# A change to a kernel

A Trainium2 kernel in raw Bass. Each change is traced through the code before it is run; then its result is given, and at the end why.

## The inputs

From the reference program:

~~~python
kernel_name = 'mk_vit_tower_d1_tok_img512_r4_93eed6'
~~~

The reference program's inputs, by name, type and shape:

~~~text
x: float32 [16, 3, 96, 96]
L0_tok_w: float32 [128, 768]
L0_tok_b: float32 [128]
L0_attn_w_q_u: float32 [128, 512]
L0_attn_w_k_u: float32 [128, 512]
L0_attn_w_v_u: float32 [128, 512]
L0_attn_w_q_c: float32 [128, 512]
L0_attn_w_k_c: float32 [128, 512]
L0_attn_w_v_c: float32 [128, 512]
L0_attn_w_out: float32 [512, 128]
L0_ffn_Wg: float32 [128, 8]
L0_ffn_W1: float32 [8, 128, 512]
L0_ffn_b1: float32 [8, 512]
L0_ffn_W2: float32 [8, 512, 128]
L0_ffn_b2: float32 [8, 128]
~~~

## The kernel

This version passes the check below. Parts that the changes do not touch are left out, as marked.

~~~python
from contextlib import ExitStack
import concourse.bass as bass
from concourse import mybir
P = 128
F32 = mybir.dt.float32
F32R = mybir.dt.float32r
ALU = mybir.AluOpType
ACT = mybir.ActivationFunctionType
AX_X = mybir.AxisListType.X
EPS = 1e-5
NEG = -1e30
QU, KU, VU, QC, KC, VC = range(6)
def vit_layer(nc, patches, tok_w, consts, small, w_qkv, w_out, w1, w2, out, dims):
    B, S, D, HEADS, DH, E, DFF, KP = (dims[k] for k in ("B", "S", "D", "HEADS", "DH", "E", "DFF", "KP"))
    T = B * S
    HT = T // 2
    CH = HEADS * DH // P
    CF = DFF // P
# ... lines 19 to 25 stand in the diff
    NT = T // TT
    NCH = E * CF
    SCALE = float(DH) ** -0.5
    assert D == P and DH == 64 and S <= 64 and WIDE <= 512 and HT <= 512 and NT * TT == T and CF == 4
    with ExitStack() as ctx:
        def sb(name, shape, dt=F32):
            return ctx.enter_context(nc.sbuf_tensor(name, shape, dt))
        def sem(name):
            return ctx.enter_context(nc.semaphore(name))
        ps = ctx.enter_context(nc.psum_tensor("ps", [P, 8, 512], F32))
        patch_sb = sb("patch_sb", [P, KP, T])
        tok_w_sb = sb("tok_w_sb", [P, KP, D])
        const_sb = sb("const_sb", [P, 2 * P + 3 * S])
        small_sb = sb("small_sb", [P, 1 + 2 * E + E * CF])
        center = const_sb[:, 0:P]
        ident = const_sb[:, P:2 * P]
# ... lines 42 to 44 left out
        b1_sb = small_sb[:, 1 + 2 * E:1 + 2 * E + E * CF]
        w_qkv_sb = sb("w_qkv_sb", [P, 6, CH * P])
        w_qkv_hi = sb("w_qkv_hi", [P, 6, CH * P], F32R)
        w_qkv_lo = sb("w_qkv_lo", [P, 6, CH * P], F32R)
        w_out_sb = sb("w_out_sb", [P, CH, D])
# ... lines 50 to 54 left out
        masks = sb("masks", [P, 3, BLK, S])
        gate_mask, look_mask, causal_mask = (masks[0:ROWS, k].rearrange("p n s -> p (n s)") for k in range(3))
        h0 = sb("h0", [P, 2, HT])
        h1 = sb("h1", [P, 2, HT])
        sq = sb("sq", [P, 2, HT])
        xc = sb("xc", [P, 2, HT])
        sd = sb("sd", [P, NT])
# ... lines 62 to 81 stand in the diff
        row_inv = sb("row_inv", [P, 2 * BLK])
        o_t = sb("o_t", [P, CH, T])
        g_max = sb("g_max", [P, NT])
        g_shift = sb("g_shift", [P, NT, E])
        g_exp = sb("g_exp", [P, NT, E])
        g_sum = sb("g_sum", [P, NT])
        g_inv = sb("g_inv", [P, NT])
        g_prob = sb("g_prob", [P, NT, E])
        g_top = sb("g_top", [P, NT, 8])
        g_two = sb("g_two", [P, NT])
        g_twoi = sb("g_twoi", [P, NT])
        g_pn = sb("g_pn", [P, 2, NT])
        g_p0i = sb("g_p0i", [P, NT])
# ... lines 95 to 113 stand in the diff
        tokw_in, const_in, small_in = sem("tokw_in"), sem("const_in"), sem("small_in")
        patch_in = [sem(f"patch_in{k}") for k in range(KP)]
        qkv_in = [sem(f"qkv_in{k}") for k in range(6)]
        wout_in, w1_in, w2_in = sem("wout_in"), sem("w1_in"), sem("w2_in")
        stored = sem("stored")
        psum_clear, fills, masks_ready, xpads_ready = sem("psum_clear"), sem("fills"), sem("masks_ready"), sem("xpads_ready")
        qkv_hi_ready, qkv_split = sem("qkv_hi_ready"), sem("qkv_split")
        emb_done, res_ready = sem("emb_done"), sem("res_ready")
        cen_done, xc_ready, sq_ready, var_done, sd_ready, rstd_ready, ndiag_ready, norm_mm, xn_ready = (
# ... lines 123 to 133 stand in the diff
        pt_done, pt_ready, pv_done, o_ready = sem("pt_done"), sem("pt_ready"), sem("pv_done"), sem("o_ready")
        proj_done = sem("proj_done")
        route_mm, route_step, route_exp, diag_ready, share_mm = (
            sem("route_mm"), sem("route_step"), sem("route_exp"), sem("diag_ready"), sem("share_mm"))
        xs_ready, xshi_ready, xs_split, ratio_ready = sem("xs_ready"), sem("xshi_ready"), sem("xs_split"), sem("ratio_ready")
        w1hi_ready, w1_split, w2hi_ready, w2_split = sem("w1hi_ready"), sem("w1_split"), sem("w2hi_ready"), sem("w2_split")
        up_done, down_done, zb_ready, ga_ready, gb_ready, hid_ready, hhi_ready, hid_split = (
            sem("up_done"), sem("down_done"), sem("zb_ready"), sem("ga_ready"), sem("gb_ready"),
            sem("hid_ready"), sem("hhi_ready"), sem("hid_split"))
        b2s_ready, b2_ready, y_ready = sem("b2s_ready"), sem("b2_ready"), sem("y_ready")
        def pair(b, n):
            return ps[:, b:b + 2, 0:n]
        emb_ps, cen_ps, norm_ps = pair(0, HT), pair(2, HT), pair(6, HT)
        var_ps = ps[0:TT, 4:6, 0:NT // 2]
        gate_ps, look_ps, sc_ps = pair(2, WIDE), pair(4, WIDE), pair(6, WIDE)
        su_ps, pt_ps, o_ps = gate_ps, look_ps, sc_ps
        attn_ps = pair(0, HT)
# ... lines 151 to 156 stand in the diff
            return pe.matmul(dst, w, x_lo, start=False, stop=last)
        block = ctx.enter_context(nc.Block())
        @block.tensor
        def _(pe):
            def layer_norm(k):
                res = h0 if k == 0 else h1
                if k == 0:
# ... lines 164 to 168 left out
                for half in range(2):
                    pe.wait_ge(sq_ready, 2 * k + half + 1)
                    for n in range(NT // 2):
                        mm = pe.matmul(var_ps[:, half, n:n + 1], sq[:, half, n * TT:(n + 1) * TT], mean_w[:, 0:1],
                                       start=True, stop=True)
                    mm.then_inc(var_done, 1)
# ... lines 175 to 177 left out
            def spread(dst, k, half):
                tiles = slice(half * NT // 2, (half + 1) * NT // 2)
                return pe.matmul(dst[:, half], ones[0:TT, :], diag[0:TT, k, tiles].rearrange("p n t -> p (n t)"),
                                 start=True, stop=True)
            pe.wait_ge(tokw_in, 16)
            for k in range(KP):
                pe.wait_ge(patch_in[k], 16)
                for half in range(2):
                    mm = pe.matmul(emb_ps[:, half], tok_w_sb[:, k], patch_sb[:, k, half * HT:(half + 1) * HT],
# ... lines 187 to 297 stand in the diff
                mm = pe.matmul(route_ps[:, n], xn2[:, n * TT:(n + 1) * TT], w_gate, start=True, stop=True)
            mm.then_inc(route_mm, 1)
            for k, dst in enumerate((share_ps, ratio_ps)):
                pe.wait_ge(diag_ready, k + 1)
                for half in range(2):
                    mm = spread(dst, k, half)
                mm.then_inc(share_mm, 1)
            def up(e, c):
                n = e * CF + c
                slot, at = c // 2, slice((c % 2) * P, (c % 2 + 1) * P)
                pe.wait_ge(w1_split, 2 * e + slot + 1)
                if not (isinstance(n, int) and n < 2):
                    pe.wait_ge(zb_ready, n - 1)
                for half in range(2):
                    mm = split_mm(pe, up_ps[c % 2][:, half], w1_hi[:, slot, at], w1_lo[:, slot, at],
                                  xs_hi[:, half], xs_lo[:, half])
                mm.then_inc(up_done, 1)
            def down(e, c):
                n = e * CF + c
                slot, at = c // 2, slice((c % 2) * P, (c % 2 + 1) * P)
                first, last = isinstance(n, int) and n == 0, isinstance(n, int) and n == NCH - 1
                pe.wait_ge(w2_split, 2 * e + slot + 1)
                pe.wait_ge(hid_split, n + 1)
                for half in range(2):
                    mm = split_mm(pe, down_ps[:, half], w2_hi[:, slot, at], w2_lo[:, slot, at],
                                  hid_hi[:, c % 2, half], hid_lo[:, c % 2, half], first=first, last=last)
                mm.then_inc(down_done, 1)
            pe.wait_ge(xs_split, 1)
            for c in range(CF):
                up(0, c)
            pe.wait_ge(ratio_ready, 1)
            for c in range(CF):
                up(1, c)
                down(0, c)
            with pe.Fori(1, E - 1) as e:
                for c in range(CF):
                    up(e + 1, c)
                    down(e, c)
            for c in range(CF):
# ... lines 337 to 342 stand in the diff
                nc.scalar.activation(h0[:, half], emb_ps[:, half], ACT.Identity, bias=tok_b).then_inc(res_ready, 1)
            def layer_norm(k):
                for half in range(2):
                    act.wait_ge(cen_done, 2 * k + half + 1)
                    nc.scalar.copy(xc[:, half], cen_ps[:, half]).then_inc(xc_ready, 1)
                act.wait_ge(var_done, 2 * k + 2)
                nc.scalar.activation(sd[0:TT, :].rearrange("p (h n) -> p h n", h=2), var_ps, ACT.Sqrt,
                                     bias=eps[0:TT]).then_inc(sd_ready, 1)
# ... lines 351 to 406 stand in the diff
                    act.wait_ge(hid_ready, n - 1)
                act.nop(nofuse=True)
                nc.scalar.activation(gb[:, s], zb[:, s], ACT.Gelu, bias=b1_sb[:, bass.ds(n, 1)]).then_inc(gb_ready, 1)
            def high_part(n, s):
                act.wait_ge(hid_ready, n + 1)
# ... lines 412 to 443 stand in the diff
                .then_inc(masks_ready, 1)
            dve.wait_ge(small_in, 16)
            nc.vector.reduce_sum(b2_sum[:], b2_sb, AX_X).then_inc(b2s_ready, 1)
            dve.wait_ge(b2s_ready, 1)
            nc.vector.tensor_scalar(b2_twice[:], b2_sum[:], 2.0, None, ALU.mult).then_inc(b2_ready, 1)
            def layer_norm(k, dst):
                for half in range(2):
                    dve.wait_ge(xc_ready, 2 * k + half + 1)
                    nc.vector.tensor_tensor(sq[:, half], xc[:, half], xc[:, half], ALU.mult).then_inc(sq_ready, 1)
                dve.wait_ge(sd_ready, k + 1)
                nc.vector.reciprocal(rstd[0:TT, :], sd[0:TT, :]).then_inc(rstd_ready, 1)
                dve.wait_ge(rstd_ready, k + 1)
                for half in range(2):
                    spread_out(0, rstd, half).then_inc(ndiag_ready, 1)
                for half in range(2):
# ... lines 459 to 464 stand in the diff
                return nc.vector.tensor_tensor(
# ... lines 466 to 533 stand in the diff
            layer_norm(1, xn2)
            steps = 0
            def done(ins):
                nonlocal steps
                steps += 1
                ins.then_inc(route_step, 1)
                dve.wait_ge(route_step, steps)
            def over_experts(v):
                return v[0:TT].rearrange("p (n o) -> p n o", o=1).broadcast_to([TT, NT, E])
            dve.wait_ge(route_mm, 1)
            done(nc.vector.tensor_reduce(g_max[0:TT], route_ps, AX_X, ALU.max))
            done(nc.vector.tensor_tensor(g_shift[0:TT], route_ps, over_experts(g_max), ALU.subtract))
            dve.wait_ge(route_exp, 1)
            done(nc.vector.tensor_reduce(g_sum[0:TT], g_exp[0:TT], AX_X, ALU.add))
            done(nc.vector.reciprocal(g_inv[0:TT], g_sum[0:TT]))
            done(nc.vector.tensor_tensor(g_prob[0:TT], g_exp[0:TT], over_experts(g_inv), ALU.mult))
# ... lines 550 to 552 left out
            done(nc.vector.tensor_tensor(g_two[0:TT], g_top[0:TT, :, 0], g_top[0:TT, :, 1], ALU.add))
            done(nc.vector.reciprocal(g_twoi[0:TT], g_two[0:TT]))
            for k in range(2):
                done(nc.vector.tensor_tensor(g_pn[0:TT, k], g_top[0:TT, :, k], g_twoi[0:TT], ALU.mult))
# ... lines 557 to 560 left out
            done(nc.vector.tensor_tensor(g_ratio[0:TT], g_pn[0:TT, 1], g_p0i[0:TT], ALU.mult))
# ... lines 562 to 565 left out
            nc.vector.tensor_tensor(xs[:], xn2[:].rearrange("p (h t) -> p h t", h=2), share_ps, ALU.mult)\
                .then_inc(xs_ready, 1)
            dve.wait_ge(xs_ready, 1)
            nc.vector.tensor_copy(xs_hi[:], xs[:]).then_inc(xshi_ready, 1)
            dve.wait_ge(xshi_ready, 1)
            nc.vector.tensor_tensor(xs_lo[:], xs[:], xs_hi[:].bitcast(F32), ALU.subtract).then_inc(xs_split, 1)
            dve.wait_ge(share_mm, 2)
            nc.vector.tensor_copy(ratio[:], ratio_ps).then_inc(ratio_ready, 1)
            dve.wait_ge(ratio_ready, 1)
            def second_share(n, s):
                dve.wait_ge(ga_ready, n + 1)
# ... lines 577 to 603 stand in the diff
            dve.wait_ge(down_done, NCH)
            for half in range(2):
                nc.vector.scalar_tensor_tensor(y[:, half], down_ps[:, half], b2_twice[:, 0:1], h1[:, half],
                                               ALU.add, ALU.add).then_inc(y_ready, 1)
        @block.gpsimd
        def _(pool):
            for m in range(6):
                pool.wait_ge(qkv_in[m], 16)
                nc.gpsimd.tensor_scalar(w_qkv_hi[:, m], w_qkv_sb[:, m], 1.0, 0.0, ALU.mult, ALU.add)\
                    .then_inc(qkv_hi_ready, 1)
                pool.wait_ge(qkv_hi_ready, m + 1)
                nc.gpsimd.tensor_tensor(w_qkv_lo[:, m], w_qkv_sb[:, m], w_qkv_hi[:, m].bitcast(F32), ALU.subtract)\
                    .then_inc(qkv_split, 1)
            def split_w1(e, slot):
                h = 2 * e + slot
                src = w1_sb[:, bass.ds(h * 2 * P, 2 * P)]
                if not (isinstance(h, int) and h < 2):
                    pool.wait_ge(up_done, 2 * h - 2)
                nc.gpsimd.tensor_copy(w1_hi[:, slot], src).then_inc(w1hi_ready, 1)
                pool.wait_ge(w1hi_ready, h + 1)
                pool.nop(nofuse=True)
                nc.gpsimd.tensor_tensor(w1_lo[:, slot], src, w1_hi[:, slot].bitcast(F32), ALU.subtract)\
                    .then_inc(w1_split, 1)
            def split_w2(e, slot):
                h = 2 * e + slot
                src = w2_sb[:, bass.ds(h * 2 * P, 2 * P)]
                if not (isinstance(h, int) and h < 2):
                    pool.wait_ge(down_done, 2 * h - 2)
                nc.gpsimd.tensor_copy(w2_hi[:, slot], src).then_inc(w2hi_ready, 1)
                pool.wait_ge(w2hi_ready, h + 1)
                pool.nop(nofuse=True)
                nc.gpsimd.tensor_tensor(w2_lo[:, slot], src, w2_hi[:, slot].bitcast(F32), ALU.subtract)\
# ... lines 636 to 641 stand in the diff
                split_w2(0, slot)
            for slot in range(2):
                split_w1(1, slot)
            with pool.Fori(1, E - 1) as e:
                for slot in range(2):
                    split_w2(e, slot)
                    split_w1(e + 1, slot)
# ... lines 649 to 651 left out
        def _(sp):
            sp.dma_start(tok_w_sb[:], tok_w).then_inc(tokw_in, 16)
            for k in range(KP):
                sp.dma_start(patch_sb[:, k], patches[:, k]).then_inc(patch_in[k], 16)
# ... lines 656 to 659 left out
            for m in range(6):
                sp.dma_start(w_qkv_sb[:, m], w_qkv[m]).then_inc(qkv_in[m], 16)
            sp.dma_start(w_out_sb[:], w_out).then_inc(wout_in, 16)
            sp.dma_start(w1_sb[:].rearrange("p (e f) -> p e f", e=E), w1).then_inc(w1_in, 16)
            sp.dma_start(w2_sb[:], w2).then_inc(w2_in, 16)
            for half in range(2):
                sp.wait_ge(y_ready, half + 1)
                sp.dma_start(out[:, half * HT:(half + 1) * HT], y[:, half]).then_inc(stored, 16)
            sp.wait_ge(stored, 32)
def constants(S):
    import numpy as np
    row, col = np.arange(S)[:, None], np.arange(S)[None, :]
    scale = np.float32(64) ** -0.5
    masks = np.zeros((P, 3, S), np.float32)
    for base in (0, 64):
        masks[base:base + S, 0] = np.where(row <= col, scale, 0)
        masks[base:base + S, 1] = np.where(row > col, 0.5, 0)
        masks[base:base + S, 2] = np.where(col <= row, 0, NEG)
    center = np.eye(P) - 1.0 / P
    return np.concatenate([center, np.eye(P), masks.reshape(P, 3 * S)], axis=1).astype(np.float32)
def kernel(**inputs):
# ... lines 681 to 684 left out
    B, C, H, W = x.shape
    pz = 16
    D = inputs["L0_tok_w"].shape[0]
    hp, wp = H // pz, W // pz
    S = hp * wp
    E, _, DFF = inputs["L0_ffn_W1"].shape
    K = C * pz * pz
    KP = K // P
    HD = inputs["L0_attn_w_q_u"].shape[1]
    dims = dict(B=B, S=S, D=D, HEADS=HD // 64, DH=64, E=E, DFF=DFF, KP=KP)
    def a(name):
        return np.asarray(inputs[name])
    patches = x.reshape(B, C, hp, pz, wp, pz).transpose(1, 3, 5, 0, 2, 4).reshape(KP, P, B * S).transpose(1, 0, 2)
    tok_w = a("L0_tok_w").T.reshape(KP, P, D).transpose(1, 0, 2)
    small = np.concatenate([a("L0_tok_b").reshape(P, 1), a("L0_ffn_b2").T, a("L0_ffn_Wg"),
                            a("L0_ffn_b1").reshape(E * DFF // P, P).T], axis=1)
    arrays = {
        "patches": patches, "tok_w": tok_w, "consts": constants(S), "small": small,
# ... lines 703 to 711 left out
    out = nc.dram_tensor("out", (D, B * S), F32, kind="ExternalOutput").ap()
# ... lines 713 to 716 left out
    return r.results[0]["out"].T.reshape(B, S, D)
~~~

## The check

Each version is built for the chip and then run in the instruction-level simulator with its race detector on. The run must end, and the outputs must be finite and agree with the reference within bounds. A version can fail by a data race, a semaphore race, a deadlock, NaN or inf, wrong values, a read of memory that it has not written, or a refusal by the build. The simulator fills memory that was never written with NaN and refuses most reads of bytes that still belong to an earlier tile.

## Change 1, to the kernel above

~~~diff
--- before.py
+++ after.py
@@ -19,7 +19,7 @@
     NB = 4
     NG = B // NB
     GT = NB * S
-    ROWS = 64 + S
+    ROWS = P
     BLK = CH * (NB // 2)
     WIDE = BLK * S
     TT = 96
@@ -62,20 +62,14 @@
         rstd = sb("rstd", [P, NT])
         xn = sb("xn", [P, T])
         xn2 = sb("xn2", [P, T])
-        x_hi = sb("x_hi", [P, NB, 64], F32R)
-        x_lo = sb("x_lo", [P, NB, 64], F32R)
-        qk = sb("qk", [P, 5, CH, GT])
-        v_sb = sb("v_sb", [P, NB // 2, CH * P])
+        x_hi = sb("x_hi", [P, B, 64], F32R)
+        x_lo = sb("x_lo", [P, B, 64], F32R)
+        qk = sb("qk", [P, 5, CH, T])
+        v_sb = sb("v_sb", [P, B // 2, CH * P])
         gate = sb("gate", [P, 2, WIDE])
-        look_t = sb("look_t", [P, 2, WIDE])
         look = sb("look", [P, 2, WIDE])
         sc_m = sb("sc_m", [P, 2, WIDE])
-        su_t = sb("su_t", [P, 2, WIDE])
-        su = sb("su", [P, 2, WIDE])
-        logit = sb("logit", [P, 2, WIDE])
-        shifted = sb("shifted", [P, 2, WIDE])
-        expd = sb("expd", [P, 2, WIDE])
-        prob = sb("prob", [P, 2, WIDE])
+        soft = sb("soft", [P, 2, WIDE])
         prob_t = sb("prob_t", [P, 2, WIDE])
         row_max = sb("row_max", [P, 2 * BLK])
         row_sum = sb("row_sum", [P, 2 * BLK])
@@ -95,19 +89,18 @@
         g_ratio = sb("g_ratio", [P, NT])
         diag = sb("diag", [P, 2, NT, TT])
         xs = sb("xs", [P, 2, HT])
-        xs_hi = sb("xs_hi", [P, 2, HT], F32R)
-        xs_lo = sb("xs_lo", [P, 2, HT], F32R)
         ratio = sb("ratio", [P, 2, HT])
-        w1_hi = sb("w1_hi", [P, 2, 2 * P], F32R)
-        w1_lo = sb("w1_lo", [P, 2, 2 * P], F32R)
-        w2_hi = sb("w2_hi", [P, 2, 2 * P], F32R)
-        w2_lo = sb("w2_lo", [P, 2, 2 * P], F32R)
-        zb = sb("zb", [P, 2, 2, HT])
-        ga = sb("ga", [P, 2, 2, HT])
-        gb = sb("gb", [P, 2, 2, HT])
-        hid = sb("hid", [P, 2, 2, HT])
-        hid_hi = sb("hid_hi", [P, 2, 2, HT], F32R)
-        hid_lo = sb("hid_lo", [P, 2, 2, HT], F32R)
+        def halves(tile, slots, start=0):
+            flat = tile[:].rearrange("p a b -> p (a b)")[:, start:start + slots * T]
+            return flat.rearrange("p (s h t) -> p s h t", s=slots, h=2)
+        ga, gb = halves(patch_sb, 4), halves(patch_sb, 2, 4 * T)
+        zb, hid = halves(w_qkv_sb, 2), halves(w_qkv_sb, 2, 2 * T)
+        def split_parts(tile):
+            flat = tile[:].rearrange("p a b -> p (a b)")
+            w = flat[:, 2 * T:2 * T + 8 * P].rearrange("p (w s n) -> p w s n", w=2, s=2)
+            return halves(tile, 2), w[:, 0], w[:, 1], halves(tile, 1, 2 * T + 8 * P)[:, 0]
+        hid_hi, w1_hi, w2_hi, xs_hi = split_parts(w_qkv_hi)
+        hid_lo, w1_lo, w2_lo, xs_lo = split_parts(w_qkv_lo)
         b2_sum = sb("b2_sum", [P, 1])
         b2_twice = sb("b2_twice", [P, 1])
         y = xs
@@ -123,11 +116,11 @@
             sem("cen_done"), sem("xc_ready"), sem("sq_ready"), sem("var_done"), sem("sd_ready"), sem("rstd_ready"),
             sem("ndiag_ready"), sem("norm_mm"), sem("xn_ready"))
         xhi_ready, x_split = sem("xhi_ready"), sem("x_split")
-        qk_done, qk_by_act, qk_by_dve, vp_done, v_ready = (
-            sem("qk_done"), sem("qk_by_act"), sem("qk_by_dve"), sem("vp_done"), sem("v_ready"))
-        gate_done, look_done, sc_done, su_done = sem("gate_done"), sem("look_done"), sem("sc_done"), sem("su_done")
-        gate_ready, lookt_ready, look_ready, scm_ready = (
-            sem("gate_ready"), sem("lookt_ready"), sem("look_ready"), sem("scm_ready"))
+        part_done = sem("part_done")
+        part_taken = [sem("part_taken0"), sem("part_taken1")]
+        look_done, sc_done, gate_done, su_done = sem("look_done"), sem("sc_done"), sem("gate_done"), sem("su_done")
+        lookt_ready, look_ready, scm_ready, gate_ready = (
+            sem("lookt_ready"), sem("look_ready"), sem("scm_ready"), sem("gate_ready"))
         sut_ready, su_ready, logit_ready, max_ready, shift_ready, exp_ready, sum_ready, inv_ready, prob_ready = (
             sem("sut_ready"), sem("su_ready"), sem("logit_ready"), sem("max_ready"), sem("shift_ready"),
             sem("exp_ready"), sem("sum_ready"), sem("inv_ready"), sem("prob_ready"))
@@ -151,6 +144,13 @@
         route_ps = ps[0:TT, 4, 0:NT * E].rearrange("p (n e) -> p n e", n=NT)
         share_ps, ratio_ps = pair(6, HT), pair(0, HT)
         down_ps, up_ps = pair(0, HT), (pair(2, HT), pair(4, HT))
+        PART_QK = (0, 5 * CH + 4)
+        PART_V = [(5 * CH if pair < 4 else 10 * CH) + pair for pair in range(B // 2)]
+        def by_vector(part):
+            h = part >= PART_QK[1]
+            return part % 2 == 1 and PART_QK[h] + 4 * h <= part < PART_QK[h] + 5 * CH
+        def taken(eng, part):
+            eng.wait_ge(part_taken[part % 2], part // 2 + 1)
         def split_mm(pe, dst, w, w_lo, x, x_lo, first=True, last=True):
             pe.matmul(dst, w, x, start=first, stop=False)
             pe.matmul(dst, w_lo, x, start=False, stop=False)
@@ -187,111 +187,133 @@
                                    start=(k == 0), stop=(k == KP - 1))
                     if k == KP - 1:
                         mm.then_inc(emb_done, 1)
-            pe.wait_ge(psum_clear, 1)
+            pe.wait_ge(psum_clear, 2)
             layer_norm(0)
-            def project_qk(g):
-                pe.wait_ge(x_split, g + 1)
-                for m in range(5):
-                    if isinstance(g, int) and g == 0:
+            def project_qk(h, first, last):
+                pe.wait_ge(x_split, h + 1)
+                for k in range(first, last):
+                    m, c = divmod(k, CH)
+                    part = PART_QK[h] + k
+                    if h == 0 and c == 0:
                         pe.wait_ge(qkv_split, m + 1)
-                    for n in range(2):
-                        part = 2 * m + n
-                        if part >= 2:
-                            pe.wait_ge(qk_by_act if n == 0 else qk_by_dve, 5 * g + m)
-                        elif not (isinstance(g, int) and g == 0):
-                            pe.wait_ge(v_ready, 2 * g)
-                        for c in range(2):
-                            ch = slice((2 * n + c) * P, (2 * n + c + 1) * P)
-                            mm = split_mm(pe, ps[:, n, c * GT:(c + 1) * GT], w_qkv_hi[:, m, ch], w_qkv_lo[:, m, ch],
-                                          x_hi[:, :, 0:S], x_lo[:, :, 0:S])
-                        mm.then_inc(qk_done, 1)
-            def project_v(g):
-                if isinstance(g, int) and g == 0:
-                    pe.wait_ge(qkv_split, 6)
-                for q in range(2):
-                    pe.wait_ge(qk_by_act if q == 0 else qk_by_dve, 5 * g + 5)
-                    two = slice(2 * q, 2 * q + 2)
-                    split_mm(pe, ps[:, q, :], x_hi[:, two].rearrange("p b s -> p (b s)"),
-                             x_lo[:, two].rearrange("p b s -> p (b s)"),
-                             w_qkv_hi[:, VC], w_qkv_lo[:, VC]).then_inc(vp_done, 1)
-            def by_head(dst, a, b):
+                    if part >= 2:
+                        taken(pe, part - 2)
+                    ch, two = slice(c * P, (c + 1) * P), slice(h * B // 2, (h + 1) * B // 2)
+                    split_mm(pe, ps[:, part % 2, 0:HT], w_qkv_hi[:, m, ch], w_qkv_lo[:, m, ch],
+                             x_hi[:, two, 0:S], x_lo[:, two, 0:S]).then_inc(part_done, 1)
+            def project_v(pair):
+                part = PART_V[pair]
+                pe.wait_ge(qkv_split, 6)
+                pe.wait_ge(x_split, 2 * pair // B + 1 if pair < B // 4 else 2)
+                taken(pe, part - 2)
+                two = slice(2 * pair, 2 * pair + 2)
+                split_mm(pe, ps[:, part % 2, :], x_hi[:, two].rearrange("p b s -> p (b s)"),
+                         x_lo[:, two].rearrange("p b s -> p (b s)"),
+                         w_qkv_hi[:, VC], w_qkv_lo[:, VC]).then_inc(part_done, 1)
+            def by_head(g, dst, a, b):
                 for blk in range(BLK):
                     c, q = divmod(blk, NB // 2)
                     for hp in range(2):
                         for bp in range(2):
-                            cols = slice((2 * q + bp) * S, (2 * q + bp + 1) * S)
+                            at = g * GT + (2 * q + bp) * S
                             rows = slice(64 * hp, 64 * hp + 64)
                             mm = pe.matmul(dst[64 * bp:64 * bp + S, hp, blk * S:(blk + 1) * S],
-                                           qk[rows, a, c, cols], qk[rows, b, c, cols], start=True, stop=True)
+                                           qk[rows, a, c, at:at + S], qk[rows, b, c, at:at + S], start=True, stop=True)
                 return mm
             def scores(g):
-                pe.wait_ge(qk_by_act, 5 * g + 5)
-                pe.wait_ge(qk_by_dve, 5 * g + 5)
-                first = isinstance(g, int) and g == 0
-                if not first:
+                h = g // 2
+                taken(pe, PART_QK[h] + 5 * CH - 2)
+                taken(pe, PART_QK[h] + 5 * CH - 1)
+                if g == 1:
+                    pe.wait_ge(lookt_ready, 1)
+                if g >= 2:
+                    pe.wait_ge(pt_ready, 2 * (g - 1))
+                by_head(g, look_ps, KU, QU).then_inc(look_done, 1)
+                if g == 1:
+                    pe.wait_ge(scm_ready, 1)
+                if g >= 2:
+                    pe.wait_ge(o_ready, 2 * (g - 1))
+                by_head(g, sc_ps, QC, KC).then_inc(sc_done, 1)
+                if g >= 1:
                     pe.wait_ge(su_ready, g)
-                pe.nop(nofuse=True)
-                by_head(gate_ps, VU, QC).then_inc(gate_done, 1)
-                if not first:
-                    pe.wait_ge(pt_ready, 2 * g)
-                    pe.nop(nofuse=True)
-                by_head(look_ps, KU, QU).then_inc(look_done, 1)
-                if not first:
-                    pe.wait_ge(o_ready, 2 * g)
-                    pe.nop(nofuse=True)
-                by_head(sc_ps, QC, KC).then_inc(sc_done, 1)
+                by_head(g, gate_ps, VU, QC).then_inc(gate_done, 1)
+            def gate_sums(g):
+                pe.wait_ge(look_ready, g + 1)
                 pe.wait_ge(gate_ready, g + 1)
-                pe.wait_ge(look_ready, g + 1)
-                pe.nop(nofuse=True)
                 for hp in range(2):
                     for blk in range(BLK):
                         for bp in range(2):
-                            rows, cols = slice(64 * bp, 64 * bp + S), slice(blk * S, (blk + 1) * S)
-                            mm = pe.matmul(su_ps[rows, hp, cols], gate[rows, hp, cols], look[rows, hp, cols],
-                                           start=True, stop=True)
+                            rows, cols = slice(64 * bp, 64 * bp + 64), slice(blk * S, (blk + 1) * S)
+                            mm = pe.matmul(su_ps[64 * bp:64 * bp + S, hp, cols], gate[rows, hp, cols],
+                                           look[rows, hp, cols], start=True, stop=True)
                 mm.then_inc(su_done, 1)
             def transpose_probs(g):
+                if g < NG - 1:
+                    pe.wait_ge(lookt_ready, g + 2)
+                else:
+                    pe.wait_ge(pt_ready, 2 * g)
                 pe.wait_ge(prob_ready, g + 1)
-                pe.nop(nofuse=True)
                 for hp in range(2):
                     for blk in range(BLK):
                         for bp in range(2):
-                            rows, cols = slice(64 * bp, 64 * bp + S), slice(blk * S, (blk + 1) * S)
-                            mm = pe.matmul(pt_ps[rows, hp, cols], prob[rows, hp, cols], ident[rows, rows],
-                                           start=True, stop=True)
+                            rows, cols = slice(64 * bp, 64 * bp + 64), slice(blk * S, (blk + 1) * S)
+                            mm = pe.matmul(pt_ps[64 * bp:64 * bp + S, hp, cols], soft[rows, hp, cols],
+                                           ident[rows, 64 * bp:64 * bp + S], start=True, stop=True)
                     mm.then_inc(pt_done, 1)
             def weighted_values(g):
-                pe.wait_ge(v_ready, 2 * g + 2)
-                pe.wait_ge(scm_ready, g + 1)
+                if g < NG - 1:
+                    pe.wait_ge(scm_ready, g + 2)
+                else:
+                    pe.wait_ge(o_ready, 2 * g)
+                for q in range(2):
+                    taken(pe, PART_V[2 * g + q])
                 for hp in range(2):
                     pe.wait_ge(pt_ready, 2 * g + hp + 1)
-                    pe.nop(nofuse=True)
                     for blk in range(BLK):
                         c, q = divmod(blk, NB // 2)
                         head = slice((2 * c + hp) * 64, (2 * c + hp + 1) * 64)
                         for bp in range(2):
-                            rows, cols = slice(64 * bp, 64 * bp + S), slice(blk * S, (blk + 1) * S)
-                            mm = pe.matmul(o_ps[64 * hp:64 * hp + 64, bp, cols], v_sb[rows, q, head],
+                            rows, cols = slice(64 * bp, 64 * bp + 64), slice(blk * S, (blk + 1) * S)
+                            mm = pe.matmul(o_ps[64 * hp:64 * hp + 64, bp, cols], v_sb[rows, 2 * g + q, head],
                                            prob_t[rows, hp, cols], start=True, stop=True)
                 mm.then_inc(pv_done, 1)
-            project_qk(0)
-            project_v(0)
-            with pe.Fori(0, NG - 1) as g:
-                scores(g)
-                project_qk(g + 1)
-                project_v(g + 1)
-                transpose_probs(g)
-                weighted_values(g)
-            scores(NG - 1)
-            transpose_probs(NG - 1)
-            weighted_values(NG - 1)
-            pe.wait_ge(o_ready, 2 * NG)
-            pe.wait_ge(wout_in, 16)
-            for half in range(2):
+            def project_out(half):
+                pe.wait_ge(o_ready, 4 * (half + 1))
+                pe.wait_ge(wout_in, 16)
+                taken(pe, PART_V[-2 + half])
                 for c in range(CH):
                     mm = pe.matmul(attn_ps[:, half], w_out_sb[:, c], o_t[:, c, half * HT:(half + 1) * HT],
                                    start=(c == 0), stop=(c == CH - 1))
                 mm.then_inc(proj_done, 1)
+            project_qk(0, 0, 5 * CH)
+            scores(0)
+            project_v(0)
+            project_v(1)
+            gate_sums(0)
+            scores(1)
+            project_v(2)
+            project_v(3)
+            project_qk(1, 0, 4)
+            transpose_probs(0)
+            weighted_values(0)
+            project_qk(1, 4, 5 * CH)
+            gate_sums(1)
+            scores(2)
+            project_v(4)
+            project_v(5)
+            transpose_probs(1)
+            weighted_values(1)
+            gate_sums(2)
+            scores(3)
+            project_v(6)
+            project_v(7)
+            transpose_probs(2)
+            weighted_values(2)
+            gate_sums(3)
+            project_out(0)
+            transpose_probs(3)
+            weighted_values(3)
+            project_out(1)
             layer_norm(1)
             pe.wait_ge(xn_ready, 4)
             for n in range(NT):
@@ -337,6 +359,7 @@
                 down(E - 1, c)
         @block.scalar
         def _(act):
+            nc.scalar.preload_act_table(ACT.Sqrt)
             act.wait_ge(small_in, 16)
             for half in range(2):
                 act.wait_ge(emb_done, half + 1)
@@ -351,56 +374,88 @@
             act.wait_ge(fills, 3)
             layer_norm(0)
             nc.scalar.preload_act_table(ACT.Tanh)
-            def take_qk(g):
-                for m in range(5):
-                    act.wait_ge(qk_done, 10 * g + 2 * m + 1)
-                    nc.scalar.copy(qk[:, m, 0:2], ps[:, 0, 0:2 * GT].rearrange("p (c t) -> p c t", c=2))\
-                        .then_inc(qk_by_act, 1)
-            def take_v(g):
-                for q in range(2):
-                    act.wait_ge(vp_done, 2 * g + q + 1)
-                    nc.scalar.copy(v_sb[:, q], ps[:, q, :]).then_inc(v_ready, 1)
-            def tanhs(g):
+            def take_qk(h, first, last):
+                for k in range(first, last):
+                    m, c = divmod(k, CH)
+                    part = PART_QK[h] + k
+                    if by_vector(part):
+                        continue
+                    act.wait_ge(part_done, part + 1)
+                    nc.scalar.copy(qk[:, m, c, h * HT:(h + 1) * HT], ps[:, part % 2, 0:HT])\
+                        .then_inc(part_taken[part % 2], 1)
+            def take_v(pair):
+                act.wait_ge(part_done, PART_V[pair] + 1)
+                nc.scalar.copy(v_sb[:, pair], ps[:, PART_V[pair] % 2, :]).then_inc(part_taken[pair % 2], 1)
+            def lookahead(g):
                 act.wait_ge(look_done, g + 1)
-                nc.scalar.activation(look_t[0:ROWS], look_ps[0:ROWS], ACT.Tanh, scale=SCALE / 2)\
+                if g >= 1:
+                    act.wait_ge(su_done, g)
+                nc.scalar.activation(look[0:ROWS], look_ps[0:ROWS], ACT.Tanh, scale=SCALE / 2)\
                     .then_inc(lookt_ready, 1)
+            def gate_tanh(g):
                 act.wait_ge(su_done, g + 1)
-                nc.scalar.activation(su_t[0:ROWS], su_ps[0:ROWS], ACT.Tanh, scale=0.5).then_inc(sut_ready, 1)
-            def softmax(g):
+                if g >= 1:
+                    act.wait_ge(pt_done, 2 * g)
+                nc.scalar.activation(soft[0:ROWS], su_ps[0:ROWS], ACT.Tanh, scale=0.5).then_inc(sut_ready, 1)
+            def exponent(g):
                 act.wait_ge(shift_ready, g + 1)
-                nc.scalar.activation(expd[0:ROWS], shifted[0:ROWS], ACT.Exp, scale=SCALE).then_inc(exp_ready, 1)
+                nc.scalar.activation(soft[0:ROWS], soft[0:ROWS], ACT.Exp, scale=SCALE).then_inc(exp_ready, 1)
+            def take_probs(g):
                 for hp in range(2):
                     act.wait_ge(pt_done, 2 * g + hp + 1)
+                    if g >= 1:
+                        act.wait_ge(pv_done, g)
                     nc.scalar.copy(prob_t[0:ROWS, hp], pt_ps[0:ROWS, hp]).then_inc(pt_ready, 1)
             def take_o(g):
                 act.wait_ge(pv_done, g + 1)
-                act.nop(nofuse=True)
                 for bp in range(2):
                     at = o_t[:].rearrange("p c (g q b s) -> p c g q b s", g=NG, b=2, s=S)
-                    dst = at[:, :, bass.ds(g, 1) if not isinstance(g, int) else slice(g, g + 1), :, bp]
-                    nc.scalar.copy(dst.rearrange("p c g q s -> p c (g q) s"),
-                                   o_ps[:, bp].rearrange("p (c q s) -> p c q s", c=CH, s=S)).then_inc(o_ready, 1)
-            take_qk(0)
+                    nc.scalar.copy(at[:, :, g, :, bp], o_ps[:, bp].rearrange("p (c q s) -> p c q s", c=CH, s=S))\
+                        .then_inc(o_ready, 1)
+            take_qk(0, 0, 5 * CH)
+            lookahead(0)
             take_v(0)
-            with act.Fori(0, NG - 1) as g:
-                tanhs(g)
-                take_qk(g + 1)
-                softmax(g)
-                take_o(g)
-                take_v(g + 1)
-            tanhs(NG - 1)
-            softmax(NG - 1)
-            take_o(NG - 1)
+            take_v(1)
+            gate_tanh(0)
+            lookahead(1)
+            exponent(0)
+            take_v(2)
+            take_v(3)
+            take_qk(1, 0, 4)
+            take_probs(0)
+            take_o(0)
+            take_qk(1, 4, 5 * CH)
+            gate_tanh(1)
+            lookahead(2)
+            exponent(1)
+            take_v(4)
+            take_v(5)
+            take_probs(1)
+            take_o(1)
+            gate_tanh(2)
+            lookahead(3)
+            exponent(2)
+            take_v(6)
+            take_v(7)
+            take_probs(2)
+            take_o(2)
+            gate_tanh(3)
+            exponent(3)
+            take_probs(3)
+            take_o(3)
+            nc.scalar.preload_act_table(ACT.Sqrt)
             layer_norm(1)
+            nc.scalar.preload_act_table(ACT.Exp)
             act.wait_ge(route_step, 2)
             nc.scalar.activation(g_exp[0:TT], g_shift[0:TT], ACT.Exp).then_inc(route_exp, 1)
             nc.scalar.preload_act_table(ACT.Gelu)
-            def gelu_first(n, s):
+            def gelu_first(n, c):
+                s = c % 2
                 act.wait_ge(up_done, n + 1)
-                if not (isinstance(n, int) and n < 2):
-                    act.wait_ge(hid_ready, n - 1)
+                if not (isinstance(n, int) and n < 4):
+                    act.wait_ge(hid_ready, n - 3)
                 act.nop(nofuse=True)
-                nc.scalar.activation(ga[:, s], up_ps[s], ACT.Gelu, bias=b1_sb[:, bass.ds(n, 1)]).then_inc(ga_ready, 1)
+                nc.scalar.activation(ga[:, c], up_ps[s], ACT.Gelu, bias=b1_sb[:, bass.ds(n, 1)]).then_inc(ga_ready, 1)
             def gelu_second(n, s):
                 act.wait_ge(zb_ready, n + 1)
                 if not (isinstance(n, int) and n < 2):
@@ -412,32 +467,30 @@
                 if not (isinstance(n, int) and n < 2):
                     act.wait_ge(down_done, n - 1)
                 nc.scalar.copy(hid_hi[:, s], hid[:, s]).then_inc(hhi_ready, 1)
-            def step(n, s):
-                gelu_first(n, s)
+            def step(n, c):
+                s = c % 2
+                gelu_first(n, c)
                 if not (isinstance(n, int) and n < 1):
                     gelu_second(n - 1, 1 - s)
                 if not (isinstance(n, int) and n < 2):
                     high_part(n - 2, s)
             for c in range(CF):
-                step(c, c % 2)
+                step(c, c)
             with act.Fori(1, E) as e:
                 for c in range(CF):
-                    step(e * CF + c, c % 2)
+                    step(e * CF + c, c)
             gelu_second(NCH - 1, 1)
             high_part(NCH - 2, 0)
             high_part(NCH - 1, 1)
         @block.vector
         def _(dve):
-            def both(ap):
-                return ap[0:ROWS]
-            def blocks(ap):
-                return ap[0:ROWS].rearrange("p h (n s) -> p (h n) s", s=S)
             nc.vector.memset(mean_w[:], 1.0 / D).then_inc(fills, 1)
             nc.vector.memset(ones[:], 1.0).then_inc(fills, 1)
             nc.vector.memset(eps[:], EPS).then_inc(fills, 1)
-            nc.vector.memset(x_hi[:].bitcast(F32), 0.0)
-            nc.vector.memset(x_lo[:].bitcast(F32), 0.0).then_inc(xpads_ready, 1)
-            nc.vector.memset(ps[32:64, 2:8, 0:WIDE], 0.0).then_inc(psum_clear, 1)
+            nc.vector.memset(x_hi[:, :, S:].bitcast(F32), 0.0).then_inc(xpads_ready, 1)
+            nc.vector.memset(x_lo[:, :, S:].bitcast(F32), 0.0).then_inc(xpads_ready, 1)
+            for above in (32, 96):
+                nc.vector.memset(ps[above:above + 32, 2:8, 0:WIDE], 0.0).then_inc(psum_clear, 1)
             dve.wait_ge(const_in, 16)
             nc.vector.tensor_copy(
                 masks[:], const_sb[:, 2 * P:].rearrange("p (k o s) -> p k o s", k=3, o=1).broadcast_to([P, 3, BLK, S]))\
@@ -459,6 +512,8 @@
                     dve.wait_ge(norm_mm, 2 * k + half + 1)
                     nc.vector.tensor_tensor(dst[:, half * HT:(half + 1) * HT], xc[:, half], norm_ps[:, half],
                                             ALU.mult).then_inc(xn_ready, 1)
+                    if k == 0:
+                        split_x(half)
             def spread_out(k, by_token, half):
                 tiles = slice(half * NT // 2, (half + 1) * NT // 2)
                 n = NT // 2
@@ -466,68 +521,79 @@
                     diag[0:TT, k, tiles],
                     ident[0:TT, 0:TT].rearrange("p (o t) -> p o t", o=1).broadcast_to([TT, n, TT]),
                     by_token[0:TT, tiles].rearrange("p (n o) -> p n o", o=1).broadcast_to([TT, n, TT]), ALU.mult)
+            def split_x(h):
+                images = slice(h * B // 2, (h + 1) * B // 2)
+                x = xn[:, h * HT:(h + 1) * HT].rearrange("p (b s) -> p b s", s=S)
+                dve.wait_ge(xn_ready, h + 1)
+                nc.vector.tensor_copy(x_hi[:, images, 0:S], x).then_inc(xhi_ready, 1)
+                dve.wait_ge(xhi_ready, h + 1)
+                nc.vector.tensor_tensor(x_lo[:, images, 0:S], x, x_hi[:, images, 0:S].bitcast(F32), ALU.subtract)\
+                    .then_inc(x_split, 1)
             layer_norm(0, xn)
-            def split_x(g):
-                dve.wait_ge(xpads_ready, 1)
-                dve.wait_ge(xn_ready, 2)
-                if not (isinstance(g, int) and g == 0):
-                    dve.wait_ge(vp_done, 2 * g)
-                x = xn[:, bass.ds(g * GT, GT)].rearrange("p (b s) -> p b s", b=NB)
-                nc.vector.tensor_copy(x_hi[:, :, 0:S], x).then_inc(xhi_ready, 1)
-                dve.wait_ge(xhi_ready, g + 1)
-                nc.vector.tensor_tensor(x_lo[:, :, 0:S], x, x_hi[:, :, 0:S].bitcast(F32), ALU.subtract)\
-                    .then_inc(x_split, 1)
-            def take_qk(g, m):
-                dve.wait_ge(qk_done, 10 * g + 2 * m + 2)
-                nc.vector.tensor_copy(qk[:, m, 2:4], ps[:, 1, 0:2 * GT].rearrange("p (c t) -> p c t", c=2))\
-                    .then_inc(qk_by_dve, 1)
+            def take_qk(h):
+                for k in range(5 * CH):
+                    part = PART_QK[h] + k
+                    if by_vector(part):
+                        m, c = divmod(k, CH)
+                        dve.wait_ge(part_done, part + 1)
+                        nc.vector.tensor_copy(qk[:, m, c, h * HT:(h + 1) * HT], ps[:, part % 2, 0:HT])\
+                            .then_inc(part_taken[part % 2], 1)
             def over(mask):
                 return mask.rearrange("p (o w) -> p o w", o=1).broadcast_to([ROWS, 2, WIDE])
-            def attention(g, more):
+            def wide(rows):
+                return rows[0:ROWS].rearrange("p (n o) -> p n o", o=1).broadcast_to([ROWS, 2 * BLK, S])
+            soft_blocks = soft[0:ROWS].rearrange("p h (n s) -> p (h n) s", s=S)
+            def mask_look(g):
+                dve.wait_ge(lookt_ready, g + 1)
+                nc.vector.scalar_tensor_tensor(look[0:ROWS], look[0:ROWS], 1.0, over(look_mask), ALU.add, ALU.mult)\
+                    .then_inc(look_ready, 1)
+            def mask_scores(g):
+                dve.wait_ge(sc_done, g + 1)
+                if g >= 1:
+                    dve.wait_ge(logit_ready, g)
+                nc.vector.tensor_tensor(sc_m[0:ROWS], sc_ps[0:ROWS], over(causal_mask), ALU.add)\
+                    .then_inc(scm_ready, 1)
+            def mask_gate(g):
                 dve.wait_ge(gate_done, g + 1)
-                nc.vector.tensor_tensor(both(gate), both(gate_ps), over(gate_mask), ALU.mult).then_inc(gate_ready, 1)
-                dve.wait_ge(lookt_ready, g + 1)
-                nc.vector.scalar_tensor_tensor(both(look), both(look_t), 1.0, over(look_mask), ALU.add, ALU.mult)\
-                    .then_inc(look_ready, 1)
-                dve.wait_ge(sc_done, g + 1)
-                nc.vector.tensor_tensor(both(sc_m), both(sc_ps), over(causal_mask), ALU.add).then_inc(scm_ready, 1)
-                if more:
-                    split_x(g + 1)
+                if g >= 1:
+                    dve.wait_ge(su_done, g)
+                nc.vector.tensor_tensor(gate[0:ROWS], gate_ps[0:ROWS], over(gate_mask), ALU.mult)\
+                    .then_inc(gate_ready, 1)
+            def logits(g):
                 dve.wait_ge(sut_ready, g + 1)
-                nc.vector.scalar_tensor_tensor(both(su), both(su_t), 1.0, both(su_ps), ALU.add, ALU.mult)\
+                nc.vector.scalar_tensor_tensor(soft[0:ROWS], soft[0:ROWS], 1.0, su_ps[0:ROWS], ALU.add, ALU.mult)\
                     .then_inc(su_ready, 1)
                 dve.wait_ge(su_ready, g + 1)
-                nc.vector.scalar_tensor_tensor(both(logit), both(su), -0.5 / SCALE, both(sc_m), ALU.mult, ALU.add)\
-                    .then_inc(logit_ready, 1)
-                if more:
-                    take_qk(g + 1, 0)
+                dve.wait_ge(scm_ready, g + 1)
+                nc.vector.scalar_tensor_tensor(soft[0:ROWS], soft[0:ROWS], -0.5 / SCALE, sc_m[0:ROWS],
+                                               ALU.mult, ALU.add).then_inc(logit_ready, 1)
                 dve.wait_ge(logit_ready, g + 1)
-                nc.vector.tensor_reduce(row_max[0:ROWS], blocks(logit), AX_X, ALU.max).then_inc(max_ready, 1)
-                if more:
-                    take_qk(g + 1, 1)
+                nc.vector.tensor_reduce(row_max[0:ROWS], soft_blocks, AX_X, ALU.max).then_inc(max_ready, 1)
                 dve.wait_ge(max_ready, g + 1)
-                nc.vector.tensor_tensor(blocks(shifted), blocks(logit), wide(row_max), ALU.subtract)\
+                nc.vector.tensor_tensor(soft_blocks, soft_blocks, wide(row_max), ALU.subtract)\
                     .then_inc(shift_ready, 1)
-                if more:
-                    take_qk(g + 1, 2)
-                    take_qk(g + 1, 3)
+            def normalise(g):
                 dve.wait_ge(exp_ready, g + 1)
-                nc.vector.tensor_reduce(row_sum[0:ROWS], blocks(expd), AX_X, ALU.add).then_inc(sum_ready, 1)
+                nc.vector.tensor_reduce(row_sum[0:ROWS], soft_blocks, AX_X, ALU.add).then_inc(sum_ready, 1)
                 dve.wait_ge(sum_ready, g + 1)
                 nc.vector.reciprocal(row_inv[0:ROWS], row_sum[0:ROWS]).then_inc(inv_ready, 1)
                 dve.wait_ge(inv_ready, g + 1)
-                nc.vector.tensor_tensor(blocks(prob), blocks(expd), wide(row_inv), ALU.mult).then_inc(prob_ready, 1)
-                if more:
-                    take_qk(g + 1, 4)
-            def wide(rows):
-                return rows[0:ROWS].rearrange("p (n o) -> p n o", o=1).broadcast_to([ROWS, 2 * BLK, S])
-            split_x(0)
-            for m in range(5):
-                take_qk(0, m)
+                nc.vector.tensor_tensor(soft_blocks, soft_blocks, wide(row_inv), ALU.mult).then_inc(prob_ready, 1)
+            take_qk(0)
             dve.wait_ge(masks_ready, 1)
-            with dve.Fori(0, NG - 1) as g:
-                attention(g, True)
-            attention(NG - 1, False)
+            mask_look(0)
+            mask_scores(0)
+            mask_gate(0)
+            for g in range(NG):
+                logits(g)
+                if g < NG - 1:
+                    mask_look(g + 1)
+                normalise(g)
+                if g < NG - 1:
+                    mask_scores(g + 1)
+                    mask_gate(g + 1)
+                if g == 0:
+                    take_qk(1)
             for half in range(2):
                 dve.wait_ge(proj_done, half + 1)
                 nc.vector.tensor_tensor(h1[:, half], attn_ps[:, half], h0[:, half], ALU.add).then_inc(res_ready, 1)
@@ -577,27 +643,29 @@
                 if not (isinstance(n, int) and n < 2):
                     dve.wait_ge(gb_ready, n - 1)
                 nc.vector.tensor_tensor(zb[:, s], up_ps[s], ratio[:], ALU.mult).then_inc(zb_ready, 1)
-            def hidden_sum(n, s):
+            def hidden_sum(n, c):
+                s = c % 2
                 dve.wait_ge(gb_ready, n + 1)
                 if not (isinstance(n, int) and n < 2):
                     dve.wait_ge(hid_split, n - 1)
-                nc.vector.tensor_tensor(hid[:, s], ga[:, s], gb[:, s], ALU.add).then_inc(hid_ready, 1)
+                nc.vector.tensor_tensor(hid[:, s], ga[:, c], gb[:, s], ALU.add).then_inc(hid_ready, 1)
             def low_part(n, s):
                 dve.wait_ge(hhi_ready, n + 1)
                 nc.vector.tensor_tensor(hid_lo[:, s], hid[:, s], hid_hi[:, s].bitcast(F32), ALU.subtract)\
                     .then_inc(hid_split, 1)
-            def step(n, s):
+            def step(n, c):
+                s = c % 2
                 second_share(n, s)
                 if not (isinstance(n, int) and n < 1):
-                    hidden_sum(n - 1, 1 - s)
+                    hidden_sum(n - 1, (c - 1) % CF)
                 if not (isinstance(n, int) and n < 2):
                     low_part(n - 2, s)
             for c in range(CF):
-                step(c, c % 2)
+                step(c, c)
             with dve.Fori(1, E) as e:
                 for c in range(CF):
-                    step(e * CF + c, c % 2)
-            hidden_sum(NCH - 1, 1)
+                    step(e * CF + c, c)
+            hidden_sum(NCH - 1, CF - 1)
             low_part(NCH - 2, 0)
             low_part(NCH - 1, 1)
             dve.wait_ge(b2_ready, 1)
@@ -636,6 +704,7 @@
                     .then_inc(w2_split, 1)
             pool.wait_ge(w1_in, 16)
             pool.wait_ge(w2_in, 16)
+            pool.wait_ge(part_done, 10 * CH + B // 2)
             for slot in range(2):
                 split_w1(0, slot)
             for slot in range(2):
~~~

### Trace

**Step 1. The hunks in order.**
- `ROWS = P`: all masked work covers 128 partitions.
- Tiles: `x_hi`/`x_lo`, `qk`, `v_sb` hold all images. Six attention tiles go, replaced by `soft` and in-place `look`.
- FFN tiles become views of `patch_sb`, `w_qkv_sb`, `w_qkv_hi`, `w_qkv_lo`; `ga` gets four slots.
- Semaphores: `part_done` and `part_taken[0/1]` replace the qk/v group.
- `PART_QK`, `PART_V`, `by_vector`, `taken` number the projections over banks 0 and 1.
- PE: attention unrolled and interleaved; `psum_clear` waited at 2.
- ACT: same, table preloads, `gelu_first` waits `hid_ready` n-3.
- DVE: pads and PSUM memsets, `split_x` inside layer norm, attention in pieces, `hidden_sum` by c.
- Pool: a wait on `part_done` before the w1/w2 splits.

**Step 2. Sizes.** The call list reaches pair 7 and group 3, so B=16, NG=4. `project_v` writes `ps[:, b, :]` from CH*P columns, so CH=4. WIDE=8S≤512 and NT*96=16S over square patch grids suggest S=36: T=576, HT=288, GT=144, WIDE=288, NT=6. KP=768/128=6 for three colour channels.

**Step 3. Do the views fit?** `patch_sb` has 3456 floats: `ga` 0..2304, `gb` 2304..3456, exact. `w_qkv_sb` has 3072: `zb` 0..1152, `hid` 1152..2304. In `w_qkv_hi`, `hid_hi` is 0..1152, the weights 1152..2176 (w=2, s=2, n=256), `xs_hi` 2176..2752. All are disjoint. Space: removed 6*2304+4608+8192+27648=54272 bytes; added 6144+34560+12288=52992. The total falls by 1280 bytes, so space cannot be the fault.

**Step 4. Are the old bytes dead when the views are written?** Pool writes `w1_hi` after `pool.wait_ge(part_done, 10 * CH + B // 2)`, 48. PE increments it 20+4+20+4=48 times, and the Trainium skill says matmuls complete in program order, so every projection read is over. `xs_hi` follows `share_mm`, later on PE. `ga` follows `up_done`, long after the embedding matmuls. `zb` overwrites bytes that Pool read before `qkv_split` 6, which PE waited on before V. The aliases are ordered.

**Step 5. Part numbering.** `PART_QK=(0, 24)`; `PART_V` is 20..23 and 44..47. PE issues 0..19, 20, 21, 22, 23, 24..27, 28..43, 44, 45, 46, 47, matching the count in `part_done`. Bank is part%2.

**Step 6. Can `part_taken[1]`, incremented by two engines, be met wrongly?** DVE takes odd 1..19 and 29..43; ACT takes 21, 23, 25, 27, 45, 47. Part p waits `taken(pe, part - 2)`, and taking p waits `part_done` p+1. So the increment for 29 follows PE's wait for 27, and the one for 45 the wait for 43. All increments of one parity form a chain; value part//2+1 has one meaning. Part 43 gives 22 on parity 1, which is 10+4+8. No semaphore race.

**Step 7. Padding rows, since ROWS now reaches 100..127.** `for above in (32, 96)` clears both in banks 2..7 over 288 columns; PE waits `psum_clear` 2, and the centring and norm matmuls then write finite values. Rows 36..63 and 100..127 of all masks are zero, by `np.zeros((P, 3, S))`. `gate` and `look` are thus zero there, so `gate_sums` with K=64 adds zero. `soft` there is a softmax of finite numbers, sum at least 1; the transpose multiplies it by `ident[rows, 64 * bp:64 * bp + S]`, zero at those rows. `prob_t` pads are finite (cleared bank, with variance in three columns per bank on some rows), and `v_sb` pads are zero since pad columns of `x_hi` and `x_lo` are zero.

**Step 8. Nobody waits on `xpads_ready` now.** `split_x` writes only columns 0:S, disjoint from the pads. PE reads pads in `project_v` after `x_split`, and already waited on `psum_clear`, raised by later DVE instructions. The Trainium skill has VectorE strictly FIFO, the next op starting after the pipe empties unless it is not held. These writes start at partition 0 and the next at 32 of PSUM; between pads and `x_split`, DVE also waits for semaphores of much later work, among them its own. The pad memsets are long complete.

**Step 9. PSUM reuse in attention.** Look banks 4, 5: `scores(1)` waits `lookt_ready` 1; `transpose_probs(0)` waits `lookt_ready` 2; `scores(2)` waits `pt_ready` 2; `transpose_probs(3)` waits `pt_ready` 6. Banks 6, 7: `scm_ready` 1, then 2 before values(0), `o_ready` 2 before `scores(2)`, `o_ready` 6 before values(3). Banks 2, 3: `gate_ready` before sums, `su_ready` g before the next gate; DVE reads `su_ps` only after ACT's `sut_ready`. At g=0, norm half 1 was read before DVE began `take_qk(0)`, and `scores(0)` waits part 19. `by_head` row tile hp writes its own bank; the other loops put row tiles in different partition halves. No collision appears.

**Step 10. SBUF reuse.** `soft`: ACT's `gate_tanh(g)` waits `pt_done` 2g. `look`: `su_done` g. `gate`: `su_done` g. `sc_m`: `logit_ready` g. `prob_t`: `pv_done` g. `row_max` is safe behind `exp_ready`, `row_inv` behind the probability chain. Each in-place DVE step waits for its predecessor. `project_out(0)` reads groups 0 and 1 after `o_ready` 4; later `o_t` writes touch other columns, and banks 0/1 are free after parts 46/47.

**Step 11. Deadlock?** g=0: sums(0) needs DVE's three masks; `scores(1)` needs `su_ready` 1, from `logits(0)` after ACT's tanh. `mask_look(1)` needs ACT's `lookahead(1)`, which only needs `look_done` 2 and `su_done` 1. PE parts 24..27 are taken by ACT alone, since DVE reaches `take_qk(1)` only after `mask_gate(1)`; that needs `gate_done` 2, already issued. Values(0) needs `scm_ready` 2, before `take_qk(1)` on DVE. Middle, g=2: `scores(3)` waits `pt_ready` 4, `o_ready` 4, produced by ACT before `gate_tanh(2)`; its gate part waits `su_ready` 3, from sums(2) already issued. Last: values(3) waits `o_ready` 6, after `take_o(2)`. All advance.

**Step 12. FFN.** `gelu_first(4, 0)` waits `hid_ready` 1, which is sum(0) reading slot 0. `hidden_sum(n - 1, (c - 1) % CF)` at c=0 uses slot 3, parity 1, correct. Loop trips have n≥4, so n-3≥1. `gb`, `hid` and up-bank waits are unchanged.

**Step 13. Weighing.** Operands are legal: one PSUM input per DVE op, 32-partition memsets at 32 and 96, N at most 512. Lines 164 to 168 are left out, but layer norm was not altered there. The riskiest access is the w1/w2 views over `w_qkv_hi`, closed by `pool.wait_ge(part_done, 10 * CH + B // 2)`. No fault was found; the forecast is a pass.

Verdict before the run: it passes the check (chance of passing: 87 in 100).

### Result

The version passed the check.

## Why change 1 passed

A near version read memory that it had not written, or went out of bounds:

~~~text
RuntimeError: Attempt to read data for sbuf tensor gate (id: 32) accessed memory that's partially uninitialized
~~~

From that version to this one:

~~~diff
--- before.py
+++ after.py
@@ -20,5 +20,5 @@
     NG = B // NB
     GT = NB * S
-    ROWS = 64 + S
+    ROWS = P
     BLK = CH * (NB // 2)
     WIDE = BLK * S
@@ -188,5 +188,5 @@
                     if k == KP - 1:
                         mm.then_inc(emb_done, 1)
-            pe.wait_ge(psum_clear, 1)
+            pe.wait_ge(psum_clear, 2)
             layer_norm(0)
             def project_qk(h, first, last):
@@ -490,5 +490,6 @@
             nc.vector.memset(x_hi[:, :, S:].bitcast(F32), 0.0).then_inc(xpads_ready, 1)
             nc.vector.memset(x_lo[:, :, S:].bitcast(F32), 0.0).then_inc(xpads_ready, 1)
-            nc.vector.memset(ps[32:64, 2:8, 0:WIDE], 0.0).then_inc(psum_clear, 1)
+            for above in (32, 96):
+                nc.vector.memset(ps[above:above + 32, 2:8, 0:WIDE], 0.0).then_inc(psum_clear, 1)
             dve.wait_ge(const_in, 16)
             nc.vector.tensor_copy(
~~~

The riskiest spot is the widened matmul operands. `gate_sums` now takes `rows = slice(64 * bp, 64 * bp + 64)`, so for bp=1 it reads partitions 64 to 127 of `gate` and `look`. With S=36 (inferred), `ROWS = 64 + S` would have `mask_gate` write only 0 to 99. Partitions 100 to 127 would then hold bytes that nothing wrote.

The near version has exactly that, and its message names `gate` as partially uninitialized. The reading instruction is not named; it is likely the `gate_sums` matmul, the only reader of `gate` printed.

`ROWS = P` makes the mask operations, tanhs and copies write all 128 partitions. They must then read written PSUM there too. The loop `for above in (32, 96)` clears 96 to 127 as well, and `pe.wait_ge(psum_clear, 2)` holds the layer-norm matmuls until both clears are done. Zero mask rows make the `gate` and `look` padding zero, and zero `ident` rows cancel the padding of `soft`. Zero `x_hi`/`x_lo` pads make the `v_sb` padding zero, so the wider contractions add nothing.

The rule comes from the check and the message: every byte that these matmul inputs cover must have been written. The old kernel read only S rows per half, `slice(64 * bp, 64 * bp + S)`, so 64+S rows were enough there.

On a chip. No chip run of this version is shown, and a pass in the simulator leaves that open.

The trace in hindsight. The forecast was right. Step 7 decided it: it followed partitions 100 to 127 through the masks, the clears and the zero pads.

Two steps are false. Step 1: "Six attention tiles go"; seven go (`look_t`, `su_t`, `su`, `logit`, `shifted`, `expd`, `prob`), and `soft` is added, so the net of six in step 3 is right. Step 9: "the other loops put row tiles in different partition halves"; in `weighted_values` row tile bp writes `o_ps[64 * hp:64 * hp + 64, bp, cols]`, so the tiles are parted by bank. No collision follows either way.

S=36 in step 2 is inferred from the asserts and square grids. The pass settles, for the simulator, the dropped `xpads_ready` wait and the alias order.

To carry over. When a change widens a matmul's partition slice past the rows that carry data, check that the added rows of both operands are written, that their PSUM source is written there, and that one factor is zero and the other finite.
